# A change to a kernel

A Trainium2 kernel in raw Bass for eight cores. Each change is traced through the code before it is run; then its result is given, and at the end why.

## The inputs

The reference program's inputs, by name, type and shape, before any split over the cores:

~~~text
x: float32 [64, 256, 256]
ctx_1024: float32 [64, 120, 256]
mask_BxSxS2_bf1: bool [64, 256, 120]
g_xattn: float32 [1]
g_ffn: float32 [1]
L0_xattn_Wk: float32 [256, 256]
L0_xattn_bk: float32 [256]
L0_xattn_Wq: float32 [256, 256]
L0_xattn_bq: float32 [256]
L0_xattn_Wv: float32 [256, 256]
L0_xattn_bv: float32 [256]
L0_xattn_Wo: float32 [256, 256]
L0_xattn_bo: float32 [256]
L0_ffn_w_router: float32 [256, 16]
L0_ffn_w_fc: float32 [16, 256, 128]
L0_ffn_w_gate: float32 [16, 256, 128]
L0_ffn_w_proj: float32 [16, 128, 256]
~~~

## The kernel

This version passes the check below. Parts that the changes do not touch are left out, as marked.

~~~python
from contextlib import ExitStack
import numpy as np
import concourse.bass as bass
from concourse import mybir
F32 = mybir.dt.float32
F32R = mybir.dt.float32r
BF16 = mybir.dt.bfloat16
U8 = mybir.dt.uint8
U32 = mybir.dt.uint32
ACT = mybir.ActivationFunctionType
ALU = mybir.AluOpType
AX = mybir.AxisListType.X
CORES = 8
ROWS = 64
B, T, C, S2, H = ROWS // CORES, 256, 256, 120, 16
P = 128
HD = C // H
TT = T // P
CC = C // P
E, K, HE = 16, 2, 128
CAP = K * T // E
GB = 4
GROUPS = B // GB
# ... lines 24 to 31 left out
QCH = SLOTS // P
EPC = P // CAP
LAST = B - 1
GATHERED = 5
COLLECTED = B - GATHERED
# ... lines 37 to 41 left out
        self.sem, self.names = sem, names
    def upto(self, name, n=0):
        return n * len(self.names) + self.names.index(name) + 1
def build(nc, x, ctx_in, mask, g_x, g_f, Wk, bk, Wq, bq, Wv, bv, Wo, bo, w_r, w_fc, w_gate, w_proj,
          c_ident, c_upper, c_causal, c_iota, c_first, c_shift, out):
    st = ExitStack()
    with st:
# ... lines 49 to 52 left out
        def steps(name, names):
            return Steps(sem(name), names.split())
        back_rows = sb("back_rows", [P, QCH * C])
        wo = back_rows[:, 0:CC * C].rearrange("p (c n) -> p c n", c=CC)
        wq, wkv = sb("wq", [P, 2, CC, C], F32R), sb("wkv", [P, 2, CC, 2 * C], F32R)
        wr = sb("wr", [P, CC, 2 * E])
        wg, wf = sb("wg", [P, E, CC, HE]), sb("wf", [P, E, CC, HE])
        wp = sb("wp", [P, E, C])
        biases = sb("biases", [P, QCH, C])
        bqb, bkb, bvb, bob = (biases[:, j] for j in range(QCH))
        tg_x, tg_f = sb("tg_x", [P, 1]), sb("tg_f", [P, 1])
# ... lines 64 to 67 left out
        causal, allow = (back_rows[:, CC * C + j * TT * S2:CC * C + (j + 1) * TT * S2].rearrange("p (t k) -> p t k", t=TT) for j in range(2))
# ... lines 69 to 71 left out
        xin = sb("xin", [P, 2, TT, C])
        in_rows = sb("in_rows", [P, QCH * C])
# ... lines 74 to 80 left out
        turn_rows = sb("turn_rows", [P, K, TT, C])
# ... lines 82 to 91 left out
        xb = sb("xb", [P, 2, TT, C])
        kf = in_rows[0:S2, 2 * CC * S2:2 * CC * S2 + C]
# ... lines 94 to 96 left out
        rows_qy = sb("rows_qy", [P, 2, TT, C])
# ... lines 98 to 106 left out
        x1 = sb("x1", [P, B, TT, C])
# ... lines 108 to 110 left out
        xn2 = sb("xn2", [P, GB, TT, C])
# ... lines 112 to 122 left out
        xh, xl = sb("xh", [P, GB, TT, C], F32R), sb("xl", [P, GB, TT, C], F32R)
        th = sb("th", [P, 2, 2, P])
        hid = sb("hid", [P, E, P])
        first_xnT = x1[:, LAST].rearrange("p t c -> p (t c)").rearrange("p (c t) -> p c t", c=CC)
# ... lines 127 to 132 left out
        comb = [by_expert(xn2[:, 2 * m:2 * m + 2].rearrange("p b t c -> p (b t c)")) for m in range(COLLECTED - 1)]
        comb.append(by_expert(biases[:, :, :].rearrange("p j c -> p (j c)")))
        kbd_rows = kbd_all[:, :]
        combT = ([qT[:, 0:QCH], qT[:, QCH:2 * QCH]],
# ... lines 137 to 141 left out
        staged_rows = sb("staged", [P, QCH, C])
        staged = (staged_rows[:, :, :], chunks(flat_rows(yu, 2)), biases[:, :, :], chunks(back_rows[:, :]))
        x2T_rows = (staged_rows[:, :, :].rearrange("p q c -> p (q c)"), hid[:, E // 2:E, :].rearrange("p e n -> p (e n)"))
        x2T = [half[:, s * CC * T:(s + 1) * CC * T].rearrange("p (c t) -> p c t", c=CC) for half in x2T_rows for s in range(2)]
        in_dram = [nc.dram_tensor(f"outputs{n}", [SLOTS, C], F32, kind="Internal").ap() for n in range(GATHERED)]
        gathered = [a[:, :, :, :] for a in (xin, rows_qy, xb, turn_rows)] + [in_rows[:, :].rearrange("p (k t c) -> p k t c", k=K, t=TT)]
        ps = {f: [st.enter_context(nc.psum_tensor(f"ps_{f}{j}", [P, 512], F32)) for j in range(2)]
              for f in ("in", "max", "score", "out")}
        score_banks = ps["score"] + ps["max"]
        masked = lambda b, u: b >= 1 and u >= 4
        rank_bank = (ps["in"][1], ps["score"][0])
# ... lines 153 to 159 stand in the diff
        staged_out, rows_in = ([sem(f"{n}{j}") for j in range(m)] for n, m in (("staged_out", STAGED), ("rows_in", ROWS_KEPT)))
        out_done = sem("out_done")
        dve_c = steps("dve_c", "idents tbo")
        act_c = steps("act_c", "k_hi q_hi v_hi gates shift")
        gps_c = steps("gps_c", "ones scales zeros k_lo q_lo v_lo")
        pe_first = steps("pe_first", "k v")
        gps_r = steps("gps_r", "cast allow maskneg")
        gps_a = steps("gps_a", "veps rstd")
        gps_x = steps("gps_x", "xb")
        gps_d = steps("gps_d", "veps rstd")
        dve_r = steps("dve_r", "any row")
# ... lines 171 to 174 left out
        gps_l = steps("gps_l", "cl")
# ... lines 176 to 187 left out
        dve_d = steps("dve_d", "rd0 rd1 y0 y1 x1 stats aggr xn2")
# ... lines 189 to 192 left out
        dve_t = steps("dve_t", "gm sub sc1 wm1 oh1 p2 m2 eq2 sc2 wm2 oh2 gs rk posd gr at slot sum idx w1 w2")
# ... lines 194 to 198 left out
        act_m = steps("act_m", "xe00 xe01 xe10 xe11 xe20 xe21 xe30 " + of_pairs("th"))
        pe_m = steps("pe_m", " ".join(f"ds{b}0 ds{b}1" for b in range(GB)) + " " + of_pairs("gf"))
        pe_o = steps("pe_o", "pj0 pj1")
        act_o = steps("act_o", "oe0 oe1")
        dve_g = steps("dve_g", "first fin")
        dve_x = steps("dve_x", "take")
        gps_m = steps("gps_m", "comb")
        pe_w = steps("pe_w", "cT0 cT1")
        act_w = steps("act_w", "cT0 cT1")
        dve_l = steps("dve_l", "wl0 wl1")
# ... lines 209 to 214 stand in the diff
                                        for m in range(3))
        IDENT = [(ident[:, :], c_ident)]
        KEYS = ((staged_k, by_row(Wk)), wk_in), ((bkb[:, :], bk.partition_broadcast(P)), bk_in)
        QUERIES = ((staged_q, by_row(Wq)), wq_in), ((bqb[:, :], bq.partition_broadcast(P)), bq_in)
        VALUES = ((staged_v, by_row(Wv)), wv_in), ((bvb[:, :], bv.partition_broadcast(P)), bv_in)
        CAUSAL = [(causal[:, :, :], c_causal)]
        SHIFT = [(staged_shift, c_shift)]
        GATES = [(tg_x[:, :], g_x.partition_broadcast(P)), (tg_f[:, :], g_f.partition_broadcast(P)),
                 (bob[:, :], bo.partition_broadcast(P)), (staged_upper, c_upper)]
        BACK = [(wo[:, :, :], by_row(Wo)), (wr[:, :, 0:E], by_row(w_r)),
# ... lines 225 to 232 left out
        def _(sp):
            def load(n):
                sp.dma_start(xin[:, n], x[n].rearrange("(t p) c -> p t c", p=P)).then_inc(x_in[n], 16)
                sp.dma_start(msk[:, n], mask[n].rearrange("(t p) k -> p t k", p=P)).then_inc(m_in[n], 16)
                sp.dma_start(cin[:, n], ctx_in[n]).then_inc(c_in[n], 16)
            def store(n):
                sp.wait_ge(dve_g.sem, dve_g.upto("fin", n))
                sp.dma_start(out[n].rearrange("(t p) c -> p t c", p=P), x1[:, n]).then_inc(out_done, 16)
            def table(entries, landed):
                for dst, src in entries:
                    sp.dma_start(dst, src).then_inc(landed, 16)
            sp.dma_start(xin[:, 0], x[0].rearrange("(t p) c -> p t c", p=P)).then_inc(x_in[0], 16)
            table(IDENT, ident_in)
            sp.dma_start(cin[:, 0], ctx_in[0]).then_inc(c_in[0], 16)
            for entry, landed in KEYS[:1] + QUERIES[:1] + KEYS[1:]:
                table([entry], landed)
            sp.dma_start(msk[:, 0], mask[0].rearrange("(t p) k -> p t k", p=P)).then_inc(m_in[0], 16)
# ... lines 250 to 253 left out
            table(GATES, gates_in)
            table(SHIFT, shift_in)
            table(BACK, back_in)
            for m, entry in enumerate(EXPERTS):
                if m % 3 == 0:
                    sp.wait_ge(act_a.sem, act_a.upto("khi", m // 3 + 1))
                    for landed in (x_in, m_in, c_in):
                        sp.wait_ge(landed[(m // 3) % 2], 16 * (m // 6 + 2))
                table([entry], experts_in)
            for n in range(GATHERED):
                sp.wait_ge(act_o.sem, act_o.upto("oe1", n))
# ... lines 265 to 271 stand in the diff
                s = b % 2
                gp.wait_ge(m_in[s], 16 * (b // 2 + 1))
                if b >= 1:
                    gp.wait_ge(dve_r.sem, dve_r.upto("any", b - 1))
                    gp.wait_ge(gps_r.sem, gps_r.upto("maskneg", b - 1))
                nc.gpsimd.tensor_tensor(held_gp[:, :], epst[:, :], power[:, :], ALU.mult)
                nc.gpsimd.tensor_copy(allow[:, :, :], msk[:, s]).then_inc(gps_r.sem, 1)
                gp.wait_ge(gps_r.sem, gps_r.upto("cast", b))
                nc.gpsimd.tensor_tensor(allow[:, :, :], allow[:, :, :], causal[:, :, :], ALU.mult).then_inc(gps_r.sem, 1)
            def mask_rows(b):
                s = b % 2
                gp.wait_ge(dve_r.sem, dve_r.upto("any", b))
                if b >= 2:
                    gp.wait_ge(pe_b.sem, pe_b.upto("shT1", b - 2))
# ... lines 286 to 290 left out
            def scale_in(b):
                gp.wait_ge(dve_n.sem, dve_n.upto("aggr", b))
                nc.gpsimd.tensor_tensor(veps[:, :], mv[:, :, 1], epst[:, :], ALU.add).then_inc(gps_a.sem, 1)
                gp.wait_ge(gps_a.sem, gps_a.upto("veps", b))
                nc.gpsimd.tensor_tensor(rstd[:, :], veps[:, :], power[:, :], ALU.pow).then_inc(gps_a.sem, 1)
            def low_context(b):
                gp.wait_ge(act_l.sem, act_l.upto("cT", b - 1))
                nc.gpsimd.tensor_tensor(cT[:, 1], cin[:, b % 2], cT[:, 0], ALU.subtract).then_inc(gps_l.sem, 1)
            def with_bias(b):
                s = b % 2
                gp.wait_ge(x_in[s], 16 * (b // 2 + 1))
                if b >= 2:
                    gp.wait_ge(dve_d.sem, dve_d.upto("x1", b - 2))
                nc.gpsimd.tensor_tensor(xb[:, s], xin[:, s], bob[:, :].unsqueeze(1).broadcast_to([P, TT, C]),
                                        ALU.add).then_inc(gps_x.sem, 1)
            def scale_out(b):
                gp.wait_ge(dve_d.sem, dve_d.upto("aggr", b))
                nc.gpsimd.tensor_tensor(veps2[:, :], mv2[:, :, 1], epst[:, :], ALU.add).then_inc(gps_d.sem, 1)
                gp.wait_ge(gps_d.sem, gps_d.upto("veps", b))
                nc.gpsimd.tensor_tensor(rstd2[:, :], veps2[:, :], power[:, :], ALU.pow).then_inc(gps_d.sem, 1)
            def low_half(b):
                gp.wait_ge(act_h.sem, act_h.upto("xh", b))
                nc.gpsimd.tensor_tensor(xl[:, b % GB], xn2[:, b % GB], xh[:, b % GB], ALU.subtract).then_inc(gps_h.sem, 1)
            def weigh(m):
                gp.wait_ge(dve_x.sem, dve_x.upto("take", m))
                for t in range(TT):
                    ins = nc.gpsimd.tensor_tensor(comb[m][:, t], comb[m][:, t], pk[:, t, GB - COLLECTED + m, :].unsqueeze(2)
                                                  .broadcast_to([P, E, CAP]), ALU.mult)
                ins.then_inc(gps_m.sem, 1)
            def gather(n):
                g, b, rows = n // GB, n % GB, gathered[n % ROWS_KEPT]
                gp.wait_ge(dve_t.sem, dve_t.upto("idx", g))
                gp.wait_ge(staged_out[n % STAGED], 16 * (n // STAGED + 1))
                if n >= ROWS_KEPT:
                    gp.wait_ge(dve_g.sem, dve_g.upto("fin", n - ROWS_KEPT))
                for t in range(TT):
                    for k in range(K):
                        nc.gpsimd.indirect_dma_start(rows[:, k, t, :], None, in_dram[n][:, :], bass.IndirectOffsetOnAxis(
                            ap=idx[:, g, t, k, b:b + 1], axis=0)).then_inc(rows_in[n % ROWS_KEPT], 16)
            def step(b):
                prev, nxt, nxt2 = b >= 1, b + 1 < B, b + 2 < B
                if nxt2 and b != 1:
                    allowed(b + 2)
                if prev:
                    scale_out(b - 1)
                if nxt2 and b == 1:
                    allowed(b + 2)
# ... lines 338 to 350 stand in the diff
            gp.wait_ge(gps_c.sem, gps_c.upto("scales"))
            nc.gpsimd.memset(vext[:, :, :, HD + 1:2 * HD], 0.0)
            nc.gpsimd.memset(vext[:, :, :, HD:HD + 1], 1.0)
            nc.gpsimd.memset(wr[:, :, E:2 * E], 0.0)
            nc.gpsimd.memset(kbd_all[:, :].bitcast(F32), 0.0).then_inc(gps_c.sem, 1)
            scale_in(0)
            gp.wait_ge(causal_in, 16 * len(CAUSAL))
            allowed(0)
            mask_rows(0)
            gp.wait_ge(act_c.sem, act_c.upto("q_hi"))
            gp.wait_ge(dve_a.sem, dve_a.upto("qlo1", 0))
            nc.gpsimd.tensor_tensor(wkv[:, 1, :, 0:C], staged_k, wkv[:, 0, :, 0:C], ALU.subtract).then_inc(gps_c.sem, 1)
            nc.gpsimd.tensor_tensor(wq[:, 1], staged_q, wq[:, 0], ALU.subtract).then_inc(gps_c.sem, 1)
            scale_in(1)
            gp.wait_ge(act_c.sem, act_c.upto("v_hi"))
            gp.wait_ge(dve_a.sem, dve_a.upto("xn", 1))
            nc.gpsimd.tensor_tensor(wkv[:, 1, :, C:2 * C], staged_v, wkv[:, 0, :, C:2 * C], ALU.subtract).then_inc(gps_c.sem, 1)
            low_context(1)
            allowed(1)
            mask_rows(1)
            gp.wait_ge(dve_c.sem, dve_c.upto("tbo"))
            with_bias(0)
            for b in range(B + 1):
                step(b)
# ... lines 375 to 383 stand in the diff
            weigh(2)
            gp.wait_ge(pe_m.sem, pe_m.upto("gf7", GROUPS - 1))
            gather(3)
            gp.wait_ge(pe_o.sem, pe_o.upto("pj1", GATHERED + 1))
            gather(GB)
        @block.scalar
        def _(act):
            def load(n):
                s, b = n % 2, n - 2
                act.wait_ge(gps_x.sem, gps_x.upto("xb", b))
                act.dma_start(xin[:, s], x[n].rearrange("(t p) c -> p t c", p=P)).then_inc(x_in[s], 16)
# ... lines 395 to 398 left out
                else:
                    act.wait_ge(gps_l.sem, gps_l.upto("cl", b - 1))
                act.dma_start(cin[:, s], ctx_in[n]).then_inc(c_in[s], 16)
            def store(m):
                act.wait_ge(dve_f.sem, dve_f.upto("fin", m))
                n = GATHERED + m
                act.dma_start(out[n].rearrange("(t p) c -> p t c", p=P), x1[:, n]).then_inc(out_done, 16)
# ... lines 406 to 441 left out
            def turn_k(b):
                act.wait_ge(pe_a.sem, pe_a.upto("kTa", b))
                blk = ps["score"][0][:, 0:4 * S2].rearrange("p (g k) -> p g k", g=4)
# ... lines 445 to 467 left out
            def high_half(b):
                act.wait_ge(dve_d.sem, dve_d.upto("xn2", b))
                if b >= GB:
                    act.wait_ge(pe_m.sem, pe_m.upto(f"ds{GB - 1}{CC - 1}", 0))
                nc.scalar.copy(xh[:, b % GB], xn2[:, b % GB]).then_inc(act_h.sem, 1)
# ... lines 473 to 477 left out
            def gates(g):
                for u in range(E // 2):
# ... lines 480 to 484 left out
                    if g == 0 and u == 1:
                        norm_turned(LAST)
# ... lines 487 to 492 left out
                    if g == 1 and u == 5:
                        weights_turned(0)
            def weights_turned(m):
                for f in range(2):
                    act.wait_ge(pe_w.sem, pe_w.upto(f"cT{f}", m))
                    nc.scalar.copy(combT[m][0][:, 2 * f:2 * f + 2, :], ps["max"][f][:, :]
                                   .rearrange("p (q t) -> p q t", q=2)).then_inc(act_w.sem, 1)
# ... lines 500 to 507 left out
            def step(b):
                prev, cur, nxt = b >= 1, b < B, b + 1 < B
                if nxt:
# ... lines 511 to 514 left out
                if b + 2 < B:
# ... lines 516 to 520 left out
                if nxt:
# ... lines 522 to 529 left out
                if nxt:
# ... lines 531 to 540 left out
                if nxt:
# ... lines 542 to 546 left out
                if nxt:
# ... lines 548 to 550 left out
                if nxt:
                    turn_q(b + 1, 1)
                if b + 2 < B:
# ... lines 554 to 561 left out
            nc.scalar.copy(wkv[:, 0, :, 0:C], staged_k).then_inc(act_c.sem, 1)
# ... lines 563 to 570 left out
            nc.scalar.copy(wkv[:, 0, :, C:2 * C], staged_v).then_inc(act_c.sem, 1)
            split_context(1)
            act.wait_ge(gates_in, 16 * len(GATES))
            nc.scalar.activation(tg_x[:, :], tg_x[:, :], ACT.Tanh)
            nc.scalar.activation(tg_f[:, :], tg_f[:, :], ACT.Tanh).then_inc(act_c.sem, 1)
            for b in range(B + 1):
                step(b)
            gates(0)
            for n in range(GB - 1):
                outputs(n)
            for b in range(GB):
                slots_filled(1, b)
            outputs(GB - 1)
            gates(1)
# ... lines 585 to 595 stand in the diff
            heads = lambda a: a.rearrange("p (h d) -> p h d", h=H)
            def moments(b, src, st_, mv_, done):
                for t in range(TT):
                    ins = V.bn_stats(st_[:, t, :], src[:, t, :])
                ins.then_inc(done.sem, 1)
                dve.wait_ge(done.sem, done.upto("stats", b))
                V.memset(held[:, :], 0.0)
                for t in range(TT):
                    ins = V.bn_aggr(mv_[:, t, :], st_[:, t, :])
                ins.then_inc(done.sem, 1)
            def normed(src, mv_, rs_, dst):
                for t in range(TT):
                    ins = V.tensor_scalar(dst[:, t, :], src[:, t, :], mv_[:, t, 0:1], rs_[:, t:t + 1],
                                          ALU.subtract, ALU.mult)
# ... lines 610 to 619 left out
            def rows(b):
# ... lines 621 to 626 left out
                V.tensor_scalar(qscale[:, s], anyk[:, s], HD ** -0.5, None, ALU.mult).then_inc(dve_r.sem, 1)
            def maxima(b, units):
                s = b % 2
                for u in units:
                    t, quad = divmod(u, 4)
                    dve.wait_ge(pe_b.sem, pe_b.upto(f"max{u}", b))
                    V.tensor_reduce(shiftq[:, s, t, quad // 2, 4 * (quad % 2):4 * (quad % 2) + 4],
                                    score_banks[u % 4][:, 0:4 * SP2].rearrange("p (h k) -> p h k", h=4),
                                    AX, ALU.max).then_inc(dve_b.sem, 1)
# ... lines 636 to 639 left out
            def bias_k(b):
# ... lines 641 to 646 left out
                V.tensor_tensor(kf[:, :], bank[0:S2, 0:C], bkb[0:S2, :], ALU.add).then_inc(dve_a.sem, 1)
            def bias_v(b):
# ... lines 649 to 652 left out
                V.tensor_tensor(vext[:, b % 2, :, 0:HD], heads(bank[0:S2, C:2 * C]), heads(bvb[0:S2, :]),
                                ALU.add).then_inc(dve_v.sem, 1)
# ... lines 655 to 658 left out
            def bias_q(b):
# ... lines 660 to 662 left out
                V.tensor_tensor(qf[:, :, :], ps["in"][1][:, :].rearrange("p (t c) -> p t c", t=TT),
                                bqb[:, :].unsqueeze(1).broadcast_to([P, TT, C]), ALU.add).then_inc(dve_a.sem, 1)
            def split_q(b):
# ... lines 666 to 668 left out
                V.tensor_scalar(qcat[:, 1, :, 0:4:2, :], heads(qf[:, 1, :]).unsqueeze(2).broadcast_to([P, H, 2, HD]),
                                scale, None, ALU.mult).then_inc(dve_a.sem, 1)
                for t in range(TT):
# ... lines 672 to 675 left out
                    for r in (1, 3):
                        ins = V.scalar_tensor_tensor(qcat[:, t, :, r, :], heads(qf[:, t, :]), qscale[:, b % 2, t:t + 1],
                                                     qcat[:, t, :, 0, :], ALU.mult, ALU.subtract)
                    ins.then_inc(dve_a.sem, 1)
            def turn_k(b):
                dve.wait_ge(pe_a.sem, pe_a.upto("kTb", b))
                blk = ps["score"][1][:, 0:4 * S2].rearrange("p (g k) -> p g k", g=4)
                V.tensor_copy(kbd[0:QK, 8:16:2, 0:S2], blk[0:QK])
                V.tensor_copy(kbd[QK:P, 9:16:2, 0:S2], blk[QK:P]).then_inc(dve_k.sem, 1)
            def heads_normed(b):
                yh = [bank[:, :].rearrange("p (h d) -> p h d", h=H) for bank in ps["out"]]
                for t in range(TT):
                    dve.wait_ge(pe_d.sem, pe_d.upto(f"yn{t}", b))
                    V.reciprocal(rden[:, t, :], yh[t][:, :, HD]).then_inc(dve_d.sem, 1)
                for t in range(TT):
                    dve.wait_ge(dve_d.sem, dve_d.upto(f"rd{t}", b))
                    V.tensor_tensor(heads(y[:, t, :]), yh[t][:, :, 0:HD],
                                    rden[:, t, :].unsqueeze(2).broadcast_to([P, H, HD]), ALU.mult).then_inc(dve_d.sem, 1)
            def residual(b):
                dve.wait_ge(pe_d.sem, pe_d.upto("wo", b))
                dve.wait_ge(gps_x.sem, gps_x.upto("xb", b))
                V.scalar_tensor_tensor(x1[:, b], ps["out"][1][:, :].rearrange("p (t c) -> p t c", t=TT), tg_x[:, 0:1],
                                       xb[:, b % 2], ALU.mult, ALU.add).then_inc(dve_d.sem, 1)
                dve.wait_ge(dve_d.sem, dve_d.upto("x1", b))
                moments(b, x1[:, b], stat2, mv2, dve_d)
            def norm_again(b):
                dve.wait_ge(dve_d.sem, dve_d.upto("aggr", b))
# ... lines 703 to 705 left out
                normed(x1[:, b], mv2, rstd2, xn2[:, b % GB]).then_inc(dve_d.sem, 1)
# ... lines 707 to 714 left out
            def choose_first(g):
# ... lines 716 to 720 left out
                V.scalar_tensor_tensor(rows_of(eq[:, :, :, :]), rows_of(glog[:, g]), 0.0, early, ALU.is_equal,
                                       ALU.mult).then_inc(dve_t.sem, 1)
# ... lines 723 to 726 left out
            def choose_second(g):
                dve.wait_ge(dve_t.sem, dve_t.upto("oh1", g))
                dve.wait_ge(act_t.sem, act_t.upto("gex", g))
                V.scalar_tensor_tensor(tiles_of(p2[:, :, :, :]), tiles_of(oh[:, :, 0]), -2.0, tiles_of(prob[:, :, :, :]),
                                       ALU.mult, ALU.add).then_inc(dve_t.sem, 1)
# ... lines 732 to 736 left out
                V.tensor_tensor(rows_of(eq[:, :, :, :]), rows_of(eq[:, :, :, :]), early, ALU.mult).then_inc(dve_t.sem, 1)
# ... lines 738 to 741 left out
                V.tensor_reduce(gs[:, :, :], prob[:, :, :, :], AX, ALU.add).then_inc(dve_t.sem, 1)
            def positions(g):
                dve.wait_ge(pe_t.sem, pe_t.upto("rk", g))
                flat = lambda a: a.rearrange("p t k b e -> p (t k b e)")
                V.tensor_tensor(flat(rk[:, :, :, :, :]), flat(oh[:, :, :, :, :]), rank_bank[g][:, 0:TT * K * GB * E],
                                ALU.mult).then_inc(dve_t.sem, 1)
                dve.wait_ge(dve_t.sem, dve_t.upto("rk", g))
                V.tensor_tensor(posd[:, :, :, :], rk[:, :, 0], rk[:, :, 1], ALU.add).then_inc(dve_t.sem, 1)
# ... lines 750 to 754 left out
            def indices(g):
                rows = lambda a: a.rearrange("p t k b e -> p (t k b) e")
                V.tensor_tensor(rows(at[:, :, :, :, :]), rows(oh[:, :, :, :, :]),
                                base[:, :].unsqueeze(1).broadcast_to([P, TT * K * GB, E]), ALU.mult).then_inc(dve_t.sem, 1)
                flat = lambda a: a.rearrange("p t k b e -> p (t k b e)")
                dve.wait_ge(dve_t.sem, dve_t.upto("at", g))
                V.scalar_tensor_tensor(flat(at[:, :, :, :, :]), flat(rk[:, :, :, :, :]), float(CAP), flat(at[:, :, :, :, :]),
                                       ALU.min, ALU.add).then_inc(dve_t.sem, 1)
                dve.wait_ge(dve_t.sem, dve_t.upto("slot", g))
                V.tensor_reduce(isum[:, :, :, :].rearrange("p t k b -> p (t k b)"), rows(at[:, :, :, :, :]), AX,
                                ALU.add).then_inc(dve_t.sem, 1)
                dve.wait_ge(dve_t.sem, dve_t.upto("sum", g))
                V.tensor_copy(idx[:, g], isum[:, :, :, :]).then_inc(dve_t.sem, 1)
                V.tensor_scalar(wk[:, g, :, 0], gr[:, :, :], tg_f[:, 0:1], None, ALU.mult).then_inc(dve_t.sem, 1)
                V.scalar_tensor_tensor(wk[:, g, :, 1], gr[:, :, :], tg_f[:, 0:1], m2[:, :, :], ALU.mult,
                                       ALU.mult).then_inc(dve_t.sem, 1)
            def weights():
                g = GROUPS - 1
                V.tensor_tensor(ohs[:, :, :, :], oh[:, :, 0], oh[:, :, 1], ALU.add).then_inc(dve_w.sem, 1)
                V.tensor_tensor(prob[:, :, :, :], prob[:, :, :, :], per_e(gr), ALU.mult).then_inc(dve_w.sem, 1)
                dve.wait_ge(dve_w.sem, dve_w.upto("prob"))
                V.tensor_tensor(pk[:, :, :, :], prob[:, :, :, :], ohs[:, :, :, :], ALU.mult).then_inc(dve_w.sem, 1)
                V.tensor_scalar(posc[:, :, :, :], posd[:, :, :, :], float(CAP), None, ALU.min).then_inc(dve_w.sem, 1)
            slot = iota[:, :].unsqueeze(1).broadcast_to([P, E, CAP])
            def dispatch(g, b):
                if b >= 2:
                    dve.wait_ge(pe_m.sem, pe_m.upto(f"ds{b - 2}1", g))
                elif g == 0:
                    for t in range(TT):
                        dve.wait_ge(pe_a.sem, pe_a.upto(f"qT{t}b", LAST))
# ... lines 785 to 789 left out
            def taken(m):
                dve.wait_ge(dve_w.sem, dve_w.upto("posc"))
                if m == COLLECTED - 1:
                    dve.wait_ge(staged_out[2], 16)
                dve.wait_ge(gps_h.sem, gps_h.upto("xl", LAST))
                for t in range(TT):
                    ins = V.tensor_tensor(comb[m][:, t], slot, posc[:, t, GB - COLLECTED + m, :].unsqueeze(2)
                                          .broadcast_to([P, E, CAP]), ALU.is_equal)
                ins.then_inc(dve_x.sem, 1)
# ... lines 799 to 803 left out
            def hidden(g, u):
# ... lines 805 to 807 left out
                V.scalar_tensor_tensor(th[:, u % 2], th[:, u % 2], 1.0, gate, ALU.add, ALU.mult).then_inc(dve_m.sem, 1)
                dve.wait_ge(dve_m.sem, dve_m.upto(f"ga{u}", g))
                V.scalar_tensor_tensor(hid[:, 2 * u:2 * u + 2, :], th[:, u % 2], 0.5, lin,
                                       ALU.mult, ALU.mult).then_inc(dve_m.sem, 1)
            def low_weights(m):
                for f in range(2):
                    dve.wait_ge(act_w.sem, act_w.upto(f"cT{f}", m))
                    hi, lo = (half[:, 2 * f:2 * f + 2, :] for half in combT[m])
# ... lines 816 to 823 left out
            def add_rows(n):
                rows = gathered[n % ROWS_KEPT]
                dve.wait_ge(rows_in[n % ROWS_KEPT], 16 * TT * K * (n // ROWS_KEPT + 1))
                for k in range(K):
                    if k:
                        dve.wait_ge(dve_g.sem, dve_g.upto("first", n))
                    for t in range(TT):
                        ins = V.scalar_tensor_tensor(x1[:, n, t, :], rows[:, k, t, :], wk[:, n // GB, t, k, n % GB:n % GB + 1],
                                                     x1[:, n, t, :], ALU.mult, ALU.add)
                    ins.then_inc(dve_g.sem, 1)
            def final(m):
                n = GATHERED + m
# ... lines 836 to 841 stand in the diff
            def gated_bias():
                dve.wait_ge(gates_in, 16 * len(GATES))
                V.tensor_copy(upper[:, :], staged_upper)
                dve.wait_ge(act_c.sem, act_c.upto("gates"))
                V.tensor_scalar(bob[:, :], bob[:, :], tg_x[:, 0:1], None, ALU.mult).then_inc(dve_c.sem, 1)
            def step(b):
                prev, cur, nxt, nxt2 = b >= 1, b < B, b + 1 < B, b + 2 < B
                if cur:
                    maxima(b, (0, 1))
                if nxt:
                    low_inputs(b + 1)
# ... lines 853 to 855 left out
                if cur:
                    maxima(b, (2, 3))
# ... lines 858 to 861 left out
                if nxt:
                    bias_k(b + 1)
                    bias_v(b + 1)
                if cur:
                    maxima(b, (4, 5))
                    maxima(b, (6, 7))
                if nxt:
# ... lines 869 to 871 left out
                if nxt:
                    bias_q(b + 1)
                if nxt2:
# ... lines 875 to 877 left out
                if nxt:
                    split_q(b + 1)
                if nxt2:
                    moments_in(b + 2)
                if b == LAST:
# ... lines 883 to 885 left out
                if nxt:
# ... lines 887 to 889 left out
                if nxt2:
# ... lines 891 to 902 left out
            V.tensor_scalar(bigident[:, :], ident[:, :], BIG, None, ALU.mult).then_inc(dve_c.sem, 1)
# ... lines 904 to 912 left out
            for b in range(B):
                step(b)
            step(B)
# ... lines 916 to 918 left out
            residual(LAST)
            norm_again(LAST)
            for u in range(E // 2):
                hidden(0, u)
                if u == 0:
                    sums(0)
                    indices(0)
                if u == 3:
                    logits(GROUPS - 1)
                    choose_first(1)
            choose_second(1)
            positions(1)
            for b in range(GB):
                dispatch(1, b)
                if b == 1:
# ... lines 934 to 947 stand in the diff
            low_weights(1)
            low_outputs(0)
            add_rows(1)
# ... lines 951 to 962 stand in the diff
            def project_first(w, m):
                for c in range(CC):
                    ins = mm(ps["out"][m][0:S2, m * C:(m + 1) * C], cin[:, 0, c, :], w[:, c, :], start=c == 0, stop=c == CC - 1)
                return ins
            def turn_inputs(b):
                in0 = ps["in"][0]
                if b == 0:
                    pe.wait_ge(c_in[0], 16)
                    pe.wait_ge(wk_in, 16)
                    project_first(staged_k, 0).then_inc(pe_first.sem, 1)
                    pe.wait_ge(ident_in, 16 * len(IDENT))
# ... lines 974 to 980 left out
            def keep_warm(n):
                for _ in range(n):
                    mm(ps["max"][0][:, :].rearrange("p (a b) -> p a b", b=P), ones[:, :],
                       ones[:, :].unsqueeze(1).broadcast_to([P, 4, P]), start=True, stop=True)
            THREE = ((0, 0), (1, 0), (0, 1))
            def project_kv(b):
                pe.wait_ge(gps_l.sem, gps_l.upto("cl", b - 1))
                pe.wait_ge(dve_a.sem, dve_a.upto("xl", b))
                pairs = [(c, x, w) for x, w in THREE for c in range(CC)]
                for n, (c, x, w) in enumerate(pairs):
                    ins = mm(ps["in"][0][0:S2, :], cT[:, x, c, :], wkv[:, w, c, :], start=n == 0, stop=n == len(pairs) - 1)
                ins.then_inc(pe_a.sem, 1)
            def project_q(b, t):
                pe.wait_ge(dve_a.sem, dve_a.upto("xl", b))
                pairs = [(c, x, w) for x, w in THREE for c in range(CC)]
                for n, (c, x, w) in enumerate(pairs):
                    ins = mm(ps["in"][1][:, t * C:(t + 1) * C], xnT[:, x, c, t * P:(t + 1) * P], wq[:, w, c, :],
# ... lines 998 to 1001 left out
            def turn_k(b):
                pe.wait_ge(dve_a.sem, dve_a.upto("klo", b))
                for f in range(2):
                    if b >= 1:
                        pe.wait_ge(act_s.sem, act_s.upto(f"e{4 + f}", b - 1))
                    for g in range(4):
                        ins = tr(ps["score"][f][:, g * S2:(g + 1) * S2].bitcast(F32R),
# ... lines 1009 to 1023 left out
            def maxima(b, units):
                s = b % 2
                pe.wait_ge(gps_r.sem, gps_r.upto("maskneg", b))
                pe.wait_ge(dve_k.sem, dve_k.upto("kTb", b))
                for u in units:
                    t, quad = divmod(u, 4)
                    bank = score_banks[u % 4]
                    if quad == 0:
                        pe.wait_ge(act_a.sem, act_a.upto(f"qT{t}b", b))
                    if masked(b, u):
                        pe.wait_ge(act_f.sem, act_f.upto(f"mask{u}", b - 1))
                    elif u >= 4:
                        pe.wait_ge(dve_b.sem, dve_b.upto(f"max{u - 4}", b))
                    elif u < 2:
                        pe.wait_ge(act_a.sem, act_a.upto("kTa", b))
                    elif b >= 1:
                        pe.wait_ge(act_s.sem, act_s.upto(f"e{u + 4}", b - 1))
                    if not masked(b, u):
                        mm(bank[:, 0:4 * SP2].rearrange("p (h k) -> p h k", h=4), bigident[:, :],
                           maskneg[:, s, t, :].unsqueeze(1).broadcast_to([P, 4, SP2]), start=True, stop=False)
                    for p in range(2):
                        g = 2 * quad + p
                        ins = mm(bank[:, p * 2 * SP2:(p + 1) * 2 * SP2], qT[:, g, t * P:(t + 1) * P],
                                 kbd[:, HP * g:HP * (g + 1), :].rearrange("p h k -> p (h k)"), start=False, stop=p == 1,
                                 skip_group_check=masked(b, u))
                    ins.then_inc(pe_b.sem, 1)
# ... lines 1050 to 1055 left out
            def scores(b, units):
                for u in units:
# ... lines 1058 to 1064 left out
                    for p in range(2):
                        h = 2 * u + p
                        dst = bank[0:S2, p * T:(p + 1) * T]
                        mm(dst, kbd[:, h, 0:S2], qT[:, u, :], start=True, stop=False)
                        ins = mm(dst, shift[:, h % MH, :], shiftT[:, h // MH, :], start=False, stop=True)
                    ins.then_inc(pe_s.sem, 1)
            def values(b, f):
                for g in (2 * f, 2 * f + 1):
                    bank = ps["out"][f]
                    if g == 2 and b >= 1:
                        pe.wait_ge(dve_d.sem, dve_d.upto("x1", b - 1))
# ... lines 1076 to 1078 left out
                    for j in range(4):
                        ins = mm(bank[32 * j:32 * (j + 1), (g % 2) * T:(g % 2 + 1) * T], vext[:, b % 2, 4 * g + j, :],
# ... lines 1081 to 1089 left out
            def turn_heads(b):
                pe.wait_ge(dve_d.sem, dve_d.upto("y1", b))
# ... lines 1092 to 1095 left out
            def attend(b):
                pe.wait_ge(act_d.sem, act_d.upto("yT", b))
                for t in range(TT):
                    for c in range(CC):
                        ins = mm(ps["out"][1][:, t * C:(t + 1) * C], yT[:, c, t * P:(t + 1) * P], wo[:, c, :],
                                 start=c == 0, stop=c == CC - 1)
                ins.then_inc(pe_d.sem, 1)
            def turn_normed(b):
                pe.wait_ge(dve_d.sem, dve_d.upto("xn2", b))
                if b + 2 < B:
                    pe.wait_ge(dve_v.sem, dve_v.upto("v", b + 2))
                for c in range(CC):
                    for t in range(TT):
                        ins = tr(norm_bank(b)[:, c * T + t * P:c * T + (t + 1) * P], xn2[:, b % GB, t, c * P:(c + 1) * P],
                                 ident[:, :])
                ins.then_inc(pe_d.sem, 1)
            def logits(g):
                pe.wait_ge(act_d.sem, act_d.upto("x2T", g * GB + GB - 1))
                for c in range(CC):
                    for b in range(GB):
                        ins = mm(ps["out"][1][2 * E * b:2 * E * (b + 1), 0:T], wr[:, c, :], x2T[b][:, c, :],
# ... lines 1117 to 1123 left out
            def rank(g):
                pe.wait_ge(dve_t.sem, dve_t.upto("oh2", g))
                if g == 0:
                    pe.wait_ge(act_a.sem, act_a.upto("qT1b", LAST))
                else:
                    pe.wait_ge(dve_m.sem, dve_m.upto("hid4", g - 1))
                for t in range(TT):
                    for k in range(K):
                        dst = rank_bank[g][:, (t * K + k) * GB * E:(t * K + k + 1) * GB * E]
                        upto = [(upper, t, k)] + [(ones, v, k) for v in range(t)] + [(ones, v, 0) for v in range(TT) if k]
                        for n, (tri, v, c) in enumerate(upto):
                            ins = mm(dst, tri[:, :], oh[:, v, c].rearrange("p b e -> p (b e)"), start=n == 0,
                                     stop=n == len(upto) - 1)
                ins.then_inc(pe_t.sem, 1)
            def dispatch(g, b):
                pe.wait_ge(gps_h.sem, gps_h.upto("xl", g * GB + b))
                for t in range(TT):
                    pe.wait_ge(dve_p.sem, dve_p.upto(f"disp{b}{t}", g))
                    for c in range(CC):
                        if t == 0:
                            if b >= 2:
                                pe.wait_ge(act_m.sem, act_m.upto(f"xe{b - 2}{c}", g))
                            elif g == 0 and b == 0:
                                pe.wait_ge(act_a.sem, act_a.upto(f"qT1{'ab'[c]}", LAST))
                                pe.wait_ge(act_d.sem, act_d.upto("x2T", LAST - 1))
                            elif g == 0:
                                pe.wait_ge(act_s.sem, act_s.upto(f"e{6 + c}", LAST))
# ... lines 1151 to 1156 left out
                        for n, half in enumerate((xh, xl)):
                            ins = mm(slot_banks[b % 2][c][:, :], half[:, b, t, c * P:(c + 1) * P],
# ... lines 1159 to 1162 left out
            def hidden(g, u):
# ... lines 1164 to 1169 left out
                for p in range(2):
                    for m, w in enumerate((wg, wf)):
                        for c in range(CC):
                            ins = mm(hidden_banks[u % 4][:, (2 * p + m) * P:(2 * p + m + 1) * P], w[:, 2 * u + p, c, :],
                                     xe[:, c, 2 * u + p, :], start=c == 0, stop=c == CC - 1)
                ins.then_inc(pe_m.sem, 1)
            def turn_weights(m):
                pe.wait_ge(gps_m.sem, gps_m.upto("comb", m))
                for f in range(2):
                    if m:
                        pe.wait_ge(dve_l.sem, dve_l.upto(f"wl{f}", m - 1))
                    for q in range(2):
                        for t in range(TT):
                            ins = tr(ps["max"][f][:, q * T + t * P:q * T + (t + 1) * P],
                                     comb[m][:, t].rearrange("p e s -> p (e s)")[:, (2 * f + q) * P:(2 * f + q + 1) * P],
                                     ident[:, :])
                    ins.then_inc(pe_w.sem, 1)
            def outputs(n):
                g, b = n // GB, n % GB
                for f in range(2):
# ... lines 1190 to 1194 left out
                        pe.wait_ge(act_o.sem, act_o.upto(f"oe{f}", n - 1))
                    if n > GATHERED:
                        pe.wait_ge(dve_o.sem, dve_o.upto(f"ol{f}", n - 1 - GATHERED))
                    for e in range(8 * f, 8 * f + 8):
                        j, q = e % EPC, e // EPC
                        ins = mm(ps["out"][f][j * CAP:(j + 1) * CAP, (q % 2) * C:(q % 2 + 1) * C],
                                 hid[:, e, b * CAP:(b + 1) * CAP], wp[:, e, :], start=True, stop=True)
                    ins.then_inc(pe_o.sem, 1)
            def collect(m):
                pe.wait_ge(dve_l.sem, dve_l.upto("wl1", m))
                pe.wait_ge(dve_o.sem, dve_o.upto("ol1", m))
# ... lines 1206 to 1227 stand in the diff
                    project_kv(b + 1)
                maxima(b, (4, 5))
                if prev:
                    turn_heads(b - 1)
                if nxt:
                    project_q(b + 1, 0)
                maxima(b, (6, 7))
                if prev:
                    attend(b - 1)
                shifts(b)
                if nxt:
# ... lines 1239 to 1242 left out
                if nxt:
# ... lines 1244 to 1249 left out
                if nxt:
                    turn_q(b + 1, 0)
                values(b, 1)
                if nxt:
# ... lines 1254 to 1260 left out
            for t in range(TT):
                for c in range(CC):
                    ins = mm(ps["in"][1][:, t * C:(t + 1) * C], first_xnT[:, c, t * P:(t + 1) * P], staged_q[:, c, :],
# ... lines 1264 to 1269 left out
            for b in range(B):
                step(b)
            dispatch(0, 0)
            heads_turned(LAST)
            dispatch(0, 1)
            turn_heads(LAST)
            dispatch(0, 2)
            dispatch(0, 3)
            attend(LAST)
            for u in range(E // 2):
                hidden(0, u)
                if u == 1:
                    turn_normed(LAST)
                if u == 2:
                    logits(GROUPS - 1)
                if u == 3:
# ... lines 1286 to 1292 stand in the diff
            outputs(GB - 1)
            for u in range(E // 2):
                hidden(1, u)
                if u == 5:
                    turn_weights(0)
# ... lines 1298 to 1305 stand in the diff
            collect(2)
_INS = ["x", "ctx_1024", "mask_BxSxS2_bf1", "g_xattn", "g_ffn", "L0_xattn_Wk", "L0_xattn_bk", "L0_xattn_Wq",
        "L0_xattn_bq", "L0_xattn_Wv", "L0_xattn_bv", "L0_xattn_Wo", "L0_xattn_bo", "L0_ffn_w_router",
        "L0_ffn_w_fc", "L0_ffn_w_gate", "L0_ffn_w_proj"]
_BY_BATCH = ("x", "ctx_1024", "mask_BxSxS2_bf1")
def _constants():
    n = np.arange(P)
    shift = np.zeros((P, MH, S2), np.float32)
    for j in range(MH):
        shift[j, j, :] = -1.0
        shift[MH + np.arange(S2), j, np.arange(S2)] = BIG
# ... lines 1317 to 1325 left out
def kernel(**inputs):
# ... lines 1327 to 1336 left out
    per_core = [{**{n: a[B * c:B * (c + 1)] for n, a in split.items()}, **shared} for c in range(CORES)]
    args = [nc.dram_tensor(n, per_core[0][n].shape, mybir.dt.from_np(per_core[0][n].dtype), kind="ExternalInput").ap()
            for n in [f"in_{name}" for name in _INS] + list(_constants())]
    out = nc.dram_tensor("out", (B, T, C), F32, kind="ExternalOutput").ap()
# ... lines 1341 to 1343 left out
~~~

## The check

Each version is built for the chip and then run in the instruction-level simulator with its race detector on. The run must end, and the outputs must be finite and agree with the reference within bounds. A version can fail by a data race, a semaphore race, a deadlock, NaN or inf, wrong values, a read of memory that it has not written, or a refusal by the build. The simulator fills memory that was never written with NaN and refuses most reads of bytes that still belong to an earlier tile. The race detector takes semaphore waits and drains, with what follows from them, as order. Queue order serves between TensorE's matmuls and transposes, except in the row-tile case below; on another engine it does not order a compute instruction's write after an earlier compute instruction's read, whatever the distance. It also counts as data races, when nothing orders them, two engines on one PSUM bank and 32-partition quadrant, reads included; two matmuls from different row tiles of one tiling mode into one bank and quadrant; and two Pool instructions in which different Q7 cores both read or both write the same 16 partitions, the cores being counted from each operand's start partition. A wait on an engine's compute instruction covers its earlier compute instructions. Most reads of SBUF or PSUM bytes last written under another tensor's name are refused, padding included.

## Change 1, to the kernel above

~~~diff
--- before.py
+++ after.py
@@ -153,7 +153,7 @@
         norm_bank = lambda b: ps["in"][0] if b < LAST else ps["out"][0]
         slot_banks = (ps["in"], ps["max"])
         hidden_banks = ps["score"] + ps["in"]
-        collect_banks = ps["in"] + ps["score"][:1]
+        collect_banks, last_banks = ps["in"], ps["score"]
         ident_in, wk_in, wv_in, wq_in, bk_in, bq_in, bv_in = (sem(n) for n in "ident_in wk_in wv_in wq_in bk_in bq_in bv_in".split())
         causal_in, shift_in, gates_in, back_in, experts_in = (sem(n) for n in "causal_in shift_in gates_in back_in experts_in".split())
         x_in, c_in, m_in = ([sem(f"{n}{j}") for j in range(2)] for n in ("x_in", "c_in", "m_in"))
@@ -209,6 +209,7 @@
         dve_o = steps("dve_o", "ol0 ol1")
         pe_c = steps("pe_c", "cl")
         dve_f = steps("dve_f", "fin")
+        pe_z, dve_z = steps("pe_z", "cl0 cl1"), steps("dve_z", "fin0 fin1")
         by_row = lambda w: w.rearrange("(c p) n -> p c n", p=P)
         staged_shift, staged_upper = work[:, 0:MH * S2], work[:, 1024:1024 + P]
         staged_k, staged_v, staged_q = (work[:, (4 + m) * CC * C:(5 + m) * CC * C].rearrange("p (c n) -> p c n", c=CC)
@@ -265,7 +266,7 @@
                 sp.dma_start(in_dram[n].rearrange("(q p) c -> p q c", p=P), staged[n % STAGED]).then_inc(staged_out[n % STAGED], 16)
             for n in range(GATHERED):
                 store(n)
-            sp.wait_ge(out_done, 16 * B)
+            sp.wait_ge(out_done, 16 * (B + 1))
         @block.gpsimd
         def _(gp):
             def allowed(b):
@@ -338,13 +339,18 @@
                 if nxt2:
                     scale_in(b + 2)
                     gp.wait_ge(dve_a.sem, dve_a.upto("xn", b + 2))
+                if b == GB + 1:
+                    gp.wait_ge(dve_t.sem, dve_t.upto("oh1", 0))
+                if nxt and not nxt2:
+                    gp.wait_ge(dve_d.sem, dve_d.upto("xn2", b - 1))
                 if nxt:
                     with_bias(b + 1)
+                if nxt2:
+                    low_context(b + 2)
                 if 2 <= b < GB + 2:
                     low_half(b - 2)
                 if nxt2:
                     mask_rows(b + 2)
-                    low_context(b + 2)
             nc.gpsimd.memset(ones[:, :], 1.0).then_inc(gps_c.sem, 1)
             nc.gpsimd.memset(power[:, :], -0.5)
             nc.gpsimd.memset(epst[:, :], EPS).then_inc(gps_c.sem, 1)
@@ -375,9 +381,9 @@
             for b in range(GB, B):
                 low_half(b)
             gather(0)
-            weigh(0)
             gp.wait_ge(pe_m.sem, pe_m.upto(f"ds{GB - 1}{CC - 1}", GROUPS - 1))
             gather(1)
+            weigh(0)
             weigh(1)
             gp.wait_ge(pe_m.sem, pe_m.upto("gf3", GROUPS - 1))
             gather(2)
@@ -585,11 +591,14 @@
             outputs(GB)
             weights_turned(1)
             outputs(GATHERED)
+            weights_turned(2)
             outputs(GATHERED + 1)
-            weights_turned(2)
             outputs(GATHERED + 2)
-            for m in range(COLLECTED):
+            for m in range(COLLECTED - 1):
                 store(m)
+            for t in range(TT):
+                act.wait_ge(dve_z.sem, dve_z.upto(f"fin{t}"))
+                act.dma_start(out[LAST].rearrange("(t p) c -> p t c", p=P)[:, t, :], x1[:, LAST, t, :]).then_inc(out_done, 16)
         @block.vector
         def _(dve):
             V = nc.vector
@@ -836,6 +845,11 @@
                 dve.wait_ge(pe_c.sem, pe_c.upto("cl", m))
                 V.scalar_tensor_tensor(x1[:, n], collect_banks[m][:, :].rearrange("p (t c) -> p t c", t=TT),
                                        tg_f[:, 0:1], x1[:, n], ALU.mult, ALU.add).then_inc(dve_f.sem, 1)
+            def last_final():
+                for t in range(TT):
+                    dve.wait_ge(pe_z.sem, pe_z.upto(f"cl{t}"))
+                    V.scalar_tensor_tensor(x1[:, LAST, t, :], last_banks[t][:, t * C:(t + 1) * C], tg_f[:, 0:1],
+                                           x1[:, LAST, t, :], ALU.mult, ALU.add).then_inc(dve_z.sem, 1)
             def tables():
                 dve.wait_ge(back_in, 16 * len(BACK))
                 V.tensor_scalar(base[:, :], first[:, :], -float(CAP), float(E * CAP - 1), ALU.mult, ALU.add)
@@ -934,14 +948,15 @@
                     sums(1)
                     indices(1)
                     weights()
-                if b >= 2:
-                    taken(b - 2)
             slots_filled(1)
+            taken(0)
             for u in range(E // 2):
                 hidden(1, u)
                 if u == 1:
+                    taken(1)
+                if u == 3:
                     taken(2)
-                if u == 3:
+                if u == 4:
                     add_rows(0)
                 if u == 6:
                     low_weights(0)
@@ -951,12 +966,12 @@
             low_outputs(1)
             low_weights(2)
             add_rows(2)
+            add_rows(3)
             low_outputs(2)
             final(0)
-            add_rows(3)
+            add_rows(GB)
             final(1)
-            add_rows(GB)
-            final(2)
+            last_final()
         @block.tensor
         def _(pe):
             mm, tr = nc.tensor.matmul, nc.tensor.transpose
@@ -1206,22 +1221,28 @@
                 pairs = [(q, w, o) for w, o in THREE for q in range(QCH)]
                 for t in range(TT):
                     for n, (q, w, o) in enumerate(pairs):
-                        ins = mm(collect_banks[m][:, t * C:(t + 1) * C], combT[m][w][:, q, t * P:(t + 1) * P],
+                        ins = mm((last_banks[t] if m == COLLECTED - 1 else collect_banks[m])[:, t * C:(t + 1) * C], combT[m][w][:, q, t * P:(t + 1) * P],
                                  oe[m][o][:, q, :], start=n == 0, stop=n == len(pairs) - 1)
-                ins.then_inc(pe_c.sem, 1)
+                    if m == COLLECTED - 1:
+                        ins.then_inc(pe_z.sem, 1)
+                if m < COLLECTED - 1:
+                    ins.then_inc(pe_c.sem, 1)
             def step(b):
                 prev, nxt = b >= 1, b + 1 < B
                 maxima(b, (0, 1))
                 if b == 0:
                     pe.wait_ge(wv_in, 16)
                     project_first(staged_v, 1).then_inc(pe_first.sem, 1)
-                if b == LAST:
-                    rank(0)
                 if nxt:
                     turn_inputs(b + 1)
+                else:
+                    maxima(b, (2, 3))
                 if prev:
                     heads_turned(b - 1)
-                maxima(b, (2, 3))
+                if nxt:
+                    maxima(b, (2, 3))
+                else:
+                    rank(0)
                 if b == 0:
                     pe.wait_ge(gps_c.sem, gps_c.upto("v_lo"))
                 if nxt:
@@ -1286,7 +1307,7 @@
                     turn_logits(GROUPS - 1)
             for n in range(GB - 1):
                 outputs(n)
-                if n == 0:
+                if n == 1:
                     rank(1)
             for b in range(GB):
                 dispatch(1, b)
@@ -1298,8 +1319,8 @@
             outputs(GB)
             turn_weights(1)
             outputs(GATHERED)
+            turn_weights(2)
             outputs(GATHERED + 1)
-            turn_weights(2)
             collect(0)
             outputs(GATHERED + 2)
             collect(1)
~~~

### Trace

1. The hunks, in order.
 - `collect_banks, last_banks = ps["in"], ps["score"]`: collects 0 and 1 keep in0 and in1. The third collect gets score0 and score1.
 - New counters `pe_z` (cl0 cl1) and `dve_z` (fin0 fin1).
 - SP's final wait becomes `16 * (B + 1)`.
 - Pool `step`: two new waits (`oh1` of group 0 at b=5, `xn2` b-1 at b=6), and `low_context` goes ahead of `low_half` and `mask_rows`.
 - Pool tail: `weigh(0)` goes after `gather(1)`.
 - ACT tail: `weights_turned(2)` before `outputs(6)`, two stores, then two half stores of `x1[:, LAST]`.
 - DVE: `last_final`; `taken(0..2)` later; `add_rows(0)` at u=4; `add_rows(3)` and `add_rows(GB)` earlier.
 - PE: `collect(2)` split by t; `rank(0)` and `maxima(7,(2,3))` reordered at b=7; `rank(1)` after `outputs(1)`; `turn_weights(2)` before `outputs(6)`.

2. Counts. SP stores 5 outputs and ACT stores 2 whole ones plus 2 halves: 9 DMAs of 16 = 144 = 16·(8+1). Only the total is waited on, so concurrent DMAs cannot satisfy a partial wait. `pe_c` gets 1 and 2 from collects 0 and 1, and `final(0)`, `final(1)` wait for 1 and 2. ACT `store(0)`, `store(1)` wait `dve_f` 1 and 2. `pe_z` and `dve_z` reach 1 and 2, one per t. `_z` has one producer each, so no wait can be met by a foreign increment.

3. Banks of `collect(2)`. t=0 writes score0 columns 0:256 and t=1 writes score1 columns 256:512. `last_final` reads `last_banks[t][:, t*C:(t+1)*C]`, the same columns. Is the former content of score1 still being read? `hidden_banks = score + in`, so `hidden(1,5)` used score1 and `hidden(1,4)` score0. DVE's `hidden(1,7)` comes before `low_weights(2)`, and `collect(2)` waits `wl1` of m=2. A wait on a DVE instruction covers DVE's earlier ones, and DVE's use of `th` follows ACT's Tanh read. Score1 is free. `rank_bank[1]` is score0, read by `positions(1)` far earlier.
 While DVE reads score0 for t=0, PE writes score1. Different banks, so the collision rule on the Trainium skill's PSUM page is kept. `final(1)` reads in1, apart from both. Each t opens with `start=n == 0`, in its own bank.

4. The half stores. DMA of t=0 reads `x1[:, LAST, 0]` while DVE writes `x1[:, LAST, 1]`: disjoint bytes. ACT waits `fin0` = 1, then `fin1` = 2. Both DMA operands are [128, 256]. The DVE operand set is one PSUM tensor, an SBUF scalar and an SBUF tensor, which is legal. `x1[:, LAST]` was written by `residual(LAST)`, whose `x1` and `aggr` steps DVE has waited on.

5. Tail deadlock. PE order: outputs(4), turn_weights(1), outputs(5), turn_weights(2), outputs(6), collect(0), outputs(7), collect(1), collect(2). ACT order matches: cT1, oe5, cT2, oe6, oe7. DVE: low_weights(1), low_outputs(0), add_rows(1), low_outputs(1), low_weights(2), add_rows(2), add_rows(3), low_outputs(2), final(0), add_rows(4), final(1), last_final.
 - `turn_weights(2)` needs `comb` 2 and `wl` of m=1. `low_weights(1)` needs only cT of m=1, already made.
 - `comb` 2 comes from `weigh(2)`, behind `gather(2)` (gf3 and staged_out[2]) and `taken(2)` at u=3. None needs outputs(6).
 - outputs(6) needs oe5 and `ol` 0; outputs(7) needs oe6 and `ol` 1.
 - `add_rows(3)` needs `gather(3)`: `gf7` and a staged copy of output 3, made before `gates(1)`.
 - `add_rows(4)` needs `gather(4)`, waiting `pj1` of n=6. PE issues that before `collect(0)`, and it needs only `ol` 0.
 - `collect(2)` needs `wl1` and `ol1` of m=2, both before final(0) on DVE.
 No cycle appears.

6. Does moving `weights_turned(2)` up overwrite something? The place of `combT[2]` is in left-out lines. What is printed: ACT's write waits `pe_w` cT of m=2, which follows `hidden(1,7)`, `turn_weights(1)` and outputs(5) on PE. The one PE reader no longer ahead of it is outputs(6), which reads `hid` and `wp`. The printed lines show no overlap. Bank reuse of max0 and max1 is held by `wl{f}` of m-1, which waited for ACT's copy.

7. `taken` moved later. It still follows `weights()` and waits `posc` and `xl` LAST. `comb[0]` and `comb[1]` lie in `xn2`; the last readers are high_half (covered through `xl`), low_half, and `turn_normed(LAST)` on PE, ahead of the group-1 dispatches that DVE has followed through `slots_filled(1)`. `comb[2]` lies in `biases` and waits `staged_out[2]`. Pool: `gather(1)` waits `ds31` of group 1, and `weigh(0)` then waits `take` 0, after `slots_filled(1)`. PE wants `comb` 0 only after `hidden(1,5)`. No circle.

8. `low_context` earlier. It writes `cT[:, 1]`, which `project_kv(b+1)` reads. Could it overtake that read now that `mask_rows` no longer precedes it? It waits `act_l` cT for b+2. That ACT write goes to `cT[:, 0]`, which `project_kv(b+1)` reads in its final pairs, `(0, 1)` in `THREE`. ACT's own write must therefore already follow the whole projection, since the passing kernel races otherwise. The same wait covers Pool.
 Deadlock at b=0: low_context(2) needs project_kv(1), which needs cl of 1, v_lo and maskneg 0, all issued earlier. `low_half(b-2)` and `mask_rows(b+2)` feed the later dispatches, `norm_again(b+2)` at the earliest, and maxima of b+2, not kv(b+1).

9. The new Pool waits. At b=6, `xn2` of 5 needs `scale_out(5)`, issued at the head of the same Pool step; `with_bias(7)` serves only `residual(7)`. Closed.
 At b=5, `oh1` of group 0 comes from `choose_first(0)`, whose call is left out. What is held behind it is xb 6, cl of 7, xl 3 and maskneg 7. The harm would come only if DVE reached `bias_k(7)`, in its step 6, before that call. `turn_normed(3)` waits `v` of 5 and must clear in0 before `turn_inputs(6)`, so x2T of 3 is ready about the end of step 4. Logits(0) can follow in step 5, and the wait's place suits a choose_first(0) in step 5 or at the head of step 6. No printed line shows a cycle, but none proves its absence.

10. PE at b=7: maxima(0,1), maxima(2,3), heads_turned(6), rank(0). Units 2 and 3 wait `e6` and `e7` of b=6, made before step 7's work. `rank(0)` uses in1 after `qT1b` of LAST, and no `project_q` follows in this step. `dispatch(0,·)` writes in1 after DVE's positions, as before. Could DVE sit in `positions(0)` while PE needs DVE for maxima(2,3) or heads_turned(6)? Maxima(2,3) needs no DVE result of this step. heads_turned's own waits are left out; its input is ACT's copy of the values, and its DVE consumer comes later. No cycle is shown.
 `rank(1)` after outputs(1): outputs(1) needs oe of 0 only, with no DVE step behind `rk` 1.

11. Weighing. Banks, counts and tail order all close. The riskiest new access is PE's write to score1 in `collect(2)`, closed by `pe.wait_ge(dve_l.sem, dve_l.upto("wl1", m))`. The residual doubt is the `oh1` wait at b=5, whose producer is unseen. Forecast: the version passes.

Verdict before the run: it passes the check (chance of passing: 80 in 100).

### Result

The version passed the check.

## Why change 1 passed

A near version failed with a data race:

~~~text
PsumBankConflict: PSUM bank conflict (core 0): DVE READ(ps_score0) and the earlier PE WRITE(ps_score0) both use PSUM bank 4, partitions 0-31, and nothing orders them: the earlier instruction is PE instruction #1578 and engine DVE is only synchronized with PE instructions through #1566.
Prior Instruction I-4078 :  PE Matmult out=[dt.float32@ps_score0_set+256:[[512, 128], [1, 256]]] in=[dt.float32r@xl_set+1792:[[2048, 128], [1, 256]], dt.float32r@xh_set+896:[[2048, 128], [1, 128]]] start_tensor_calc=False stop_tensor_calc=True tile_size=(128, 128) tile_position=(0, 0)  update:S[pe_z]++1
[cut]
~~~

From that version to this one:

~~~diff
--- before.py
+++ after.py
@@ -154,5 +154,5 @@
         slot_banks = (ps["in"], ps["max"])
         hidden_banks = ps["score"] + ps["in"]
-        collect_banks = ps["in"] + ps["score"][:1]
+        collect_banks, last_banks = ps["in"], ps["score"]
         ident_in, wk_in, wv_in, wq_in, bk_in, bq_in, bv_in = (sem(n) for n in "ident_in wk_in wv_in wq_in bk_in bq_in bv_in".split())
         causal_in, shift_in, gates_in, back_in, experts_in = (sem(n) for n in "causal_in shift_in gates_in back_in experts_in".split())
@@ -849,5 +849,5 @@
                 for t in range(TT):
                     dve.wait_ge(pe_z.sem, pe_z.upto(f"cl{t}"))
-                    V.scalar_tensor_tensor(x1[:, LAST, t, :], collect_banks[COLLECTED - 1][:, t * C:(t + 1) * C], tg_f[:, 0:1],
+                    V.scalar_tensor_tensor(x1[:, LAST, t, :], last_banks[t][:, t * C:(t + 1) * C], tg_f[:, 0:1],
                                            x1[:, LAST, t, :], ALU.mult, ALU.add).then_inc(dve_z.sem, 1)
             def tables():
@@ -1222,5 +1222,5 @@
                 for t in range(TT):
                     for n, (q, w, o) in enumerate(pairs):
-                        ins = mm(collect_banks[m][:, t * C:(t + 1) * C], combT[m][w][:, q, t * P:(t + 1) * P],
+                        ins = mm((last_banks[t] if m == COLLECTED - 1 else collect_banks[m])[:, t * C:(t + 1) * C], combT[m][w][:, q, t * P:(t + 1) * P],
                                  oe[m][o][:, q, :], start=n == 0, stop=n == len(pairs) - 1)
                     if m == COLLECTED - 1:
~~~

The riskiest spot is the split of `collect(2)`. PE now signals `cl0` after the t=0 half, and DVE reads that half while PE is still writing the t=1 half. The code keeps this safe with `last_banks[t]`: t=0 stays in score0 and t=1 goes to score1, so the overlapping read and write use different banks.

The near version took both halves from `collect_banks[COLLECTED - 1]`, which is score0. Its message names a PE write at `ps_score0_set+256`, the t=1 columns, updating `pe_z`, against a DVE read ordered only through PE #1566. With QCH = 4, each t issues 3·4 = 12 matmuls, and 1578 − 12 = 1566. So #1566 is likely the `cl0` matmul and the read is likely the t=0 half. The columns are disjoint, but the bank is one.

The deciding rule is that two engines may not use one PSUM bank and quadrant unordered. The message applies it, and the Trainium skill's PSUM page measures it on trn2 for disjoint columns too. The near version on a chip: not run. Before the change, one `pe_c` increment after both halves covered the read.

The trace in hindsight. The forecast was right, and step 3 decided it: "Different banks, so the collision rule" holds. Two side remarks are false. Step 5 says outputs(6) "needs only `ol` 0", yet it also waits `oe` 5, as the same step states, and queues behind `turn_weights(2)`, which needs `comb` 2. Step 9's "What is held behind it is xb 6, cl of 7, xl 3 and maskneg 7" omits `scale_out(5)`, next on Pool at b=6.

Steps 3 (ACT's Tanh read), 5 (the rest of `low_weights`), 6 (`combT[2]`), 8 (`split_context`), 9 (the `choose_first(0)` call) and 10 (waits of `heads_turned`, `outputs`) rested on left-out lines. The pass settles step 9's open deadlock doubt in the simulator. No second fault was claimed.

To carry over. When one completion signal over a PSUM bank is split so that another engine may read the first part early, check that the part still being written lies in another bank or quadrant; disjoint columns are not enough.
